# A change to a kernel

A Trainium2 kernel in raw Bass. Each change is traced through the code before it is run; then its result is given, and at the end why.

## The inputs

From the reference program:

~~~python
kernel_name = 'mk_cond_resid_d1_seqx_r2_bba3f0'
_drawn_inputs = setup_inputs
def setup_inputs(seed: int=0):
    np.random.seed(seed)
    _w = jnp.asarray
    def _rec_inputs():
        import jax
        import jax.numpy as jnp
        _rk = jax.random.key(seed)
        x = -0.000125 + 0.9999 * jax.random.normal(jax.random.fold_in(_rk, 1), (16, 512, 512), jnp.float32)
        _lenS = 512 - jax.random.randint(jax.random.fold_in(_rk, 7), (16,), 0, max(1, 512 // 4) + 1, jnp.int32)
        _lenS2 = 512 - jax.random.randint(jax.random.fold_in(_rk, 8), (16,), 0, max(1, 512 // 4) + 1, jnp.int32)
        cond_1024 = -0.00493535 + 1.00056 * jax.random.normal(jax.random.fold_in(_rk, 11), (16, 512), jnp.float32)
        return (x, cond_1024)
    x, cond_1024 = _rec_inputs()
    def _L0_cond_setup():
        import jax, jax.numpy as jnp
        import numpy as np
        import math
        N, T, D, H = (64, 256, 512, 512)
        key = jax.random.key(seed)
        k1, k2, k3, k4 = jax.random.split(key, 4)
        x = jax.random.normal(k1, (N, T, D), dtype=jnp.float32)
        h0 = jax.random.normal(k2, (N, H), dtype=jnp.float32)
        Wx = jax.random.normal(k3, (D, 4 * H), dtype=jnp.float32) / math.sqrt(D)
        Wh = jax.random.normal(k4, (H, 4 * H), dtype=jnp.float32) / math.sqrt(H)
        b = jnp.zeros((4 * H,), dtype=jnp.float32)
        return {'x': x, 'h0': h0, 'Wx': Wx, 'Wh': Wh, 'b': b}
    _L0_cond_all = _L0_cond_setup()
    _L0_cond_in = {k: v for k, v in _L0_cond_all.items() if k in ('Wx', 'Wh', 'b')}
    del _L0_cond_all
    return {'x': x, 'cond_1024': cond_1024, 'L0_cond_Wx': _L0_cond_in['Wx'], 'L0_cond_Wh': _L0_cond_in['Wh'], 'L0_cond_b': _L0_cond_in['b']}
def setup_inputs(seed=0):
    import zlib
    import numpy as np
    out = dict(_drawn_inputs(seed))
    spreads = {'L0_cond_b': (0.0, 0.1)}
    factors = {}
    for name, (base, spread) in spreads.items():
        noise = np.random.default_rng([zlib.crc32(name.encode()), seed]).standard_normal(out[name].shape)
        drawn = base * np.exp(spread * noise) if base else spread * noise
        out[name] = jnp.asarray(drawn.astype(out[name].dtype))
    for name, factor in factors.items():
        out[name] = (out[name] * factor).astype(out[name].dtype)
    return out
~~~

## The kernel

This version passes the check below.

~~~python
from contextlib import ExitStack
import concourse.bass as bass
from concourse import mybir
ALU = mybir.AluOpType
ACT = mybir.ActivationFunctionType
AX = mybir.AxisListType
F32 = mybir.dt.float32
F16 = mybir.dt.float16
BF16 = mybir.dt.bfloat16
I32 = mybir.dt.int32
TINY = 2.0 ** -60
H_SCALE = 2.0 ** 13
G, Q, C, B = 4, 4, 4, 16
NG = 2
CHUNK = 16
QUARTER = 4
QUARTERS = CHUNK // QUARTER
PE_LOW = 3
LATE_PAIRS = {0: 4, 5: 5, 6: 6, 9: 7}
GATE_ORDER = (3, 1, 0, 2)
def lstm_kernel(nc, x, h0, wx, wh, bias, out):
    P, T = out.shape[0], out.shape[1]
    F = C * B
    CHUNKS = T // CHUNK
    HALF = CHUNK // 2
    GL = 256
    assert P == 128 and T % CHUNK == 0 and CHUNKS >= 2 and x.shape[1] == T // 2
    with ExitStack() as ctx:
        def sb(name, shape, dt):
            return ctx.enter_context(nc.sbuf_tensor(name, shape, dt))
        def psum(name, shape, dt):
            return ctx.enter_context(nc.psum_tensor(name, shape, dt))
        def sem(name):
            return ctx.enter_context(nc.semaphore(name))
        w32 = {k: sb(f"{k}32", [128, C, NG * Q, GL], F32) for k in ("wx", "wh")}
        w_high = {k: sb(f"{k}_high", [128, C, NG * Q, GL], F16) for k in ("wx", "wh")}
        w_low = {k: sb(f"{k}_low", [128, C, NG * Q, GL], F16) for k in ("wx", "wh")}
        b_rows = sb("b_rows", [128, NG, GL], F32)
        h0_feat = sb("h0_feat", [128, C, B], F32)
        ones = sb("ones", [128, 128], F32)
        ones_16 = sb("ones_16", [128, 512], BF16)
        diagonal = sb("diagonal", [128, 128], I32)
        minus_unit = sb("minus_unit", [128, 128], F16)
        wx_units = [sb(f"wx_unit{k}", [128, 128], F32) for k in range(2)]
        wx_tops = sb("wx_tops", [128, C + 1], F32)
        wh_tops = sb("wh_tops", [128, C + 1], F32)
        h0_top = sb("h0_top", [128, 1], F32)
        tops = sb("tops", [128, 3], F32)
        exponents = sb("exponents", [128, 3], I32)
        scale_bits = sb("scale_bits", [128, 3], I32)
        inverse_bits = sb("inverse_bits", [128, 3], I32)
        wx_scale, wh_scale, h0_scale = (scale_bits[:, n:n + 1].bitcast(F32) for n in range(3))
        wx_inverse, wh_inverse = (inverse_bits[:, n:n + 1].bitcast(F32) for n in range(2))
        half_scale = sb("half_scale", [128, 2], F32)
        top_scale = sb("top_scale", [128, 1], F32)
        one_gate = sb("one_gate", [128, 1], F32)
        h0_cap = sb("h0_cap", [128, 1], F32)
        factors = sb("factors", [128, 2], F32)
        h0_scaling = sb("h0_scaling", [128, 1], F32)
        one_two = sb("one_two", [128, 2], F32)
        step_shares = sb("step_shares", [128, 2], F32)
        step_inverse = sb("step_inverse", [128, 2], F32)
        mask_base = sb("mask_base", [128, 2], F32)
        x_tops = sb("x_tops", [128, QUARTERS + 1], F32)
        x_top = sb("x_top", [128, 1], BF16)
        x_exponent = sb("x_exponent", [128, 1], I32)
        x_scale_bits = sb("x_scale_bits", [128, 1], I32)
        acc_scale = sb("acc_scale", [128, 1], F32)
        acc_inverse = sb("acc_inverse", [128, 1], I32)
        first_inverse = sb("first_inverse", [128, 2], F32)
        scales = [sb(f"scales{i}", [128, 2], F32) for i in range(2)]
        masks = [sb(f"masks{i}", [128, 2], F32) for i in range(2)]
        x_ring = [sb(f"x_ring{i}", [128, CHUNK // 2, 2 * F], F32) for i in range(2)]
        x_halves = sb("x_halves", [128, CHUNK // 2, C, 2, 2 * B], F16)
        step_mask = sb("step_mask", [128, 2], F32)
        out_ring = [sb(f"out_ring{i}", [128, HALF, F], F32) for i in range(2)]
        h_halves = [sb(f"h_halves{i}", [128, C, 3, B], F16) for i in range(2)]
        h_feat = [sb(f"h_feat{i}", [128, C, B], F32) for i in range(2)]
        turned = [sb(f"turned{n}", [128, 8, 2, B], F32) for n in range(NG)]
        o_preact = [sb(f"o_preact{n}", [128, 2, B], F32) for n in range(NG)]
        gates = [[sb(f"gates{p}{n}", [128, 5, 2 * B], F32) for n in range(NG)] for p in range(2)]
        products = [sb(f"products{n}", [128, 2, 2 * B], F32) for n in range(NG)]
        acc = [psum(f"acc{p}", [128, NG, 512], F32) for p in range(2)]
        x_accs = psum("x_accs", [128, 2, NG, GL], F32)
        x_acc = [x_accs[:, i] for i in range(2)]
        mailbox = [psum(f"mailbox{n}", [128, 512], F32) for n in range(NG)]
        preact = [mailbox[n][:, 0:96].rearrange("p (k b) -> p k b", b=B) for n in range(NG)]
        cell = [mailbox[n][:, 128:128 + 2 * B] for n in range(NG)]
        wx_sums = mailbox[0][:, 256:260]
        x_sums = mailbox[1][:, 256:257]
        wh_sums = mailbox[0][:, 260:264]
        spare = mailbox[1][:, 0:512]
        rooms = [acc[p][:].rearrange("p b (q g) -> p b q g", g=GL) for p in range(2)]
        rooms.append(x_accs[:].rearrange("p b n g -> p b n g"))
        room_of = (0, 1, 2, 0, 1, 0)
        room_free = (0, 0, 0, 1, 2, 4)
        cell_tanh = [mailbox[n][:, 480:480 + 2 * B] for n in range(NG)]
        wx_loaded = [sem(f"wx_loaded{c}") for c in range(C)]
        wh_loaded = [sem(f"wh_loaded{c}") for c in range(C)]
        b_loaded = sem("b_loaded")
        h0_loaded = sem("h0_loaded")
        x_loaded = [sem(f"x_loaded{i}") for i in range(2)]
        out_free = [sem(f"out_free{i}") for i in range(2)]
        ones_ready = sem("ones_ready")
        zeroed = sem("zeroed")
        dve_setup = sem("dve_setup")
        tops_ready = sem("tops_ready")
        sums_ready = sem("sums_ready")
        wx_scale_ready = sem("wx_scale_ready")
        wh_scale_ready = sem("wh_scale_ready")
        wx_high_done = sem("wx_high_done")
        wh_high_done = sem("wh_high_done")
        wx_low_done = sem("wx_low_done")
        wx_last_high = sem("wx_last_high")
        wx_last_low = sem("wx_last_low")
        diagonal_ready = sem("diagonal_ready")
        minus_ready = sem("minus_ready")
        units_ready = sem("units_ready")
        low_placed = sem("low_placed")
        wh_low_done = sem("wh_low_done")
        b_ready = sem("b_ready")
        pool_consts = sem("pool_consts")
        h0_scaled = sem("h0_scaled")
        base_ready = sem("base_ready")
        first_x_high = sem("first_x_high")
        inverses_ready = sem("inverses_ready")
        x_tops_done = sem("x_tops_done")
        x_top_ready = sem("x_top_ready")
        x_sum_ready = sem("x_sum_ready")
        x_scale_ready = sem("x_scale_ready")
        scale_step = sem("scale_step")
        x_high_ready = sem("x_high_ready")
        x_ready = sem("x_ready")
        bias_placed = sem("bias_placed")
        x_summed = sem("x_summed")
        acc_filled = sem("acc_filled")
        mask_cleared = sem("mask_cleared")
        mask_ready = sem("mask_ready")
        acc_ready = sem("acc_ready")
        turned_ready = sem("turned_ready")
        preact_ready = sem("preact_ready")
        gates_ready = sem("gates_ready")
        o_preact_ready = [sem(f"o_preact_ready{n}") for n in range(NG)]
        products_ready = sem("products_ready")
        cell_ready = sem("cell_ready")
        cell_kept = sem("cell_kept")
        h_parts_ready = [sem(f"h_parts_ready{n}") for n in range(NG)]
        h_high_ready = sem("h_high_ready")
        h_feat_ready = sem("h_feat_ready")
        h_ready = sem("h_ready")
        out_ready = sem("out_ready")
        block = ctx.enter_context(nc.Block())
        @block.sync
        def _(sp):
            for c in range(C):
                sp.dma_start(w32["wx"][:, c, 0:Q], wx[:, c, 0:Q]).then_inc(wx_loaded[c], 16)
            sp.dma_start(x_ring[0][:], x[:, 0:CHUNK // 2, :]).then_inc(x_loaded[0], 16)
            for c in range(C):
                sp.dma_start(w32["wh"][:, c, 0:Q], wh[:, c, 0:Q]).then_inc(wh_loaded[c], 16)
            sp.wait_ge(wh_loaded[C - 1], 32)
            sp.dma_start(x_ring[1][:], x[:, CHUNK // 2:CHUNK, :]).then_inc(x_loaded[1], 16)
            for first in range(0, T, QUARTER):
                chunk, at = divmod(first, CHUNK)
                half, slot = divmod(at, HALF)
                if first + QUARTER == T:
                    continue
                sp.wait_ge(out_ready, first + QUARTER)
                sp.dma_start(out[:, first:first + QUARTER, :], out_ring[half][:, slot:slot + QUARTER]).then_inc(out_free[half], 16)
                if chunk + 2 < CHUNKS:
                    ahead = first // 2 + CHUNK
                    sp.dma_start(x_ring[chunk % 2][:, at // 2:at // 2 + QUARTER // 2], x[:, ahead:ahead + QUARTER // 2, :])\
                        .then_inc(x_loaded[chunk % 2], 16)
            for begin, end in ((T - QUARTER, T - 1), (T - 1, T)):
                sp.wait_ge(out_ready, end)
                sp.dma_start(out[:, begin:end, :], out_ring[1][:, begin % HALF:begin % HALF + end - begin]).then_inc(out_free[1], 16)
            sp.wait_ge(out_free[0], 32 * CHUNKS + 1)
            sp.wait_ge(out_free[1], 32 * CHUNKS + 17)
        @block.gpsimd
        def _(pool):
            pool.memset(ones[:], 1.0).then_inc(ones_ready, 1)
            pool.memset(ones_16[:], 1.0).then_inc(ones_ready, 1)
            pool.iota(diagonal[:], [[1, 128]], base=0, channel_multiplier=-1).then_inc(diagonal_ready, 1)
            for p in range(2):
                pool.memset(h_halves[p][:], 0.0).then_inc(zeroed, 1)
                for n in range(NG):
                    pool.memset(gates[p][n][:], 0.0).then_inc(zeroed, 1)
            for half in range(2):
                pool.memset(out_ring[half][:], 0.0).then_inc(out_free[half], 1)
            for k in range(2):
                pool.memset(one_two[:, k:k + 1], 1.0 + k).then_inc(pool_consts, 1)
                pool.memset(step_shares[:, k:k + 1], (1.0 + k) / H_SCALE).then_inc(pool_consts, 1)
            for parity in range(2):
                pool.memset(step_mask[:, parity:parity + 1], parity).then_inc(mask_cleared, 1)
            pool.wait_ge(mask_cleared, 2)
            for j in range(Q):
                for parity in range(2):
                    pool.memset(step_mask[32 * j:32 * j + B, parity:parity + 1], 1 - parity).then_inc(mask_ready, 1)
            pool.wait_ge(mask_ready, 2 * Q)
            for half in range(2):
                pool.wait_ge(out_free[half], 1)
            pool.wait_ge(units_ready, 2)
            for cols, scale in ((slice(0, 64), scale_bits[:, 0:1].bitcast(F32)), (slice(64, GL), half_scale[:, 0:1])):
                pool.tensor_scalar(w_high["wx"][:, C - 1, :, cols], w32["wx"][:, C - 1, :, cols], scale, None, ALU.mult)\
                    .then_inc(wx_last_high, 1)
            pool.wait_ge(b_loaded, 16)
            pool.tensor_scalar(b_rows[:, :, 64:GL], b_rows[:, :, 64:GL], 0.5, None, ALU.mult).then_inc(b_ready, 1)
            pool.wait_ge(scale_step, 4)
            pool.tensor_scalar(x_halves[:, 0:2, :, 0, :], x_ring[0][:, 0:2, :].rearrange("p t (c b) -> p t c b", b=2 * B),
                               scales[0][:, 0:1], None, ALU.mult).then_inc(first_x_high, 1)
            pool.wait_ge(zeroed, 6)
            pool.wait_ge(h0_scaled, 1)
            pool.tensor_scalar(h_halves[1][:, :, 1, :], h0_feat[:], h0_scaling[:], None, ALU.mult).then_inc(h_high_ready, NG)
            pool.wait_ge(pool_consts, 4)
            pool.tensor_scalar(mask_base[:], step_mask[:], wh_scale, H_SCALE, ALU.mult, ALU.mult).then_inc(base_ready, 1)
            pool.tensor_scalar(step_inverse[:], step_shares[:], wh_inverse, None, ALU.mult).then_inc(inverses_ready, 1)
            pool.wait_ge(scale_step, 5)
            pool.tensor_scalar(first_inverse[:], one_two[:], acc_inverse[:].bitcast(F32), None, ALU.mult).then_inc(inverses_ready, 1)
            pool.wait_ge(base_ready, 1)
            pool.tensor_scalar(masks[0][:], mask_base[:], acc_inverse[:].bitcast(F32), None, ALU.mult).then_inc(x_scale_ready, 1)
            for t in range(T):
                pool.wait_ge(turned_ready, NG * t + 1)
                pool.tensor_tensor(o_preact[0][:], turned[0][:, 6:8, 0, :], turned[0][:, 6:8, 1, :], ALU.add)\
                    .then_inc(o_preact_ready[0], 1)
        @block.scalar
        def _(act):
            for c in range(C):
                act.dma_start(w32["wx"][:, c, Q:], wx[:, c, Q:]).then_inc(wx_loaded[c], 16)
            act.dma_start(h0_feat[:], h0).then_inc(h0_loaded, 16)
            for c in range(C):
                act.dma_start(w32["wh"][:, c, Q:], wh[:, c, Q:]).then_inc(wh_loaded[c], 16)
            act.dma_start(b_rows[:], bias).then_inc(b_loaded, 16)
            act.wait_ge(ones_ready, 2)
            act.activation(one_gate[:], ones[:, 0:1], ACT.Sigmoid)
            def high_of_w(k, n, c, done):
                act.activation(w_high[k][:, c, :, 0:64], w32[k][:, c, :, 0:64], ACT.Copy, scale=scale_bits[:, n:n + 1].bitcast(F32))
                act.activation(w_high[k][:, c, :, 64:GL], w32[k][:, c, :, 64:GL], ACT.Copy, scale=half_scale[:, n:n + 1])\
                    .then_inc(done, 1)
            def high_of_x(chunk, q):
                two = slice(QUARTER // 2 * q, QUARTER // 2 * (q + 1))
                act.activation(x_halves[:, two, :, 0, :], x_ring[chunk % 2][:, two, :].rearrange("p t (c b) -> p t c b", b=2 * B),
                               ACT.Copy, scale=scales[chunk % 2][:, 0:1]).then_inc(x_high_ready, 1)
            first_rescale = [act.alloc_register(f"first_rescale{k}") for k in range(2)]
            rescale = [act.alloc_register(f"rescale{k}") for k in range(2)]
            b_scale = [act.alloc_register(f"b_scale{p}") for p in range(2)]
            def place_bias(pair):
                act.activation(x_acc[pair % 2], b_rows[:], ACT.Copy, scale=b_scale[2 * pair // CHUNK % 2]).then_inc(bias_placed, 1)
            def fill(t):
                mask = masks[t // CHUNK % 2] if t > 0 else step_mask
                act.activation(acc[t % 2][:, :, 0:GL], x_acc[t // 2 % 2], ACT.Copy, scale=mask[:, t % 2:t % 2 + 1])\
                    .then_inc(acc_filled, 1)
            def take_low(k):
                c, n = divmod(k, NG)
                act.wait_ge(low_placed, k + 1)
                act.activation(w_low["wx"][:, c, n * Q:(n + 1) * Q].rearrange("p (b q) g -> p b q g", q=2), rooms[room_of[k]], ACT.Copy)\
                    .then_inc(wx_low_done, 1)
            act.wait_ge(wx_scale_ready, 1)
            high_of_w("wx", 0, 0, wx_high_done)
            high_of_w("wx", 0, 1, wx_high_done)
            take_low(0)
            high_of_w("wx", 0, 2, wx_high_done)
            take_low(1)
            take_low(2)
            take_low(3)
            act.wait_ge(wh_scale_ready, 1)
            high_of_w("wh", 1, 0, wh_high_done)
            take_low(4)
            high_of_w("wh", 1, 1, wh_high_done)
            act.wait_ge(scale_step, 4)
            act.reg_load(b_scale[0], scales[0][0:1, 1:2].bitcast(I32))
            act.wait_ge(b_ready, 1)
            act.wait_ge(wx_low_done, 3)
            place_bias(0)
            take_low(5)
            high_of_w("wh", 1, 2, wh_high_done)
            act.wait_ge(mask_ready, 2 * Q)
            act.wait_ge(x_summed, 1)
            act.wait_ge(wx_low_done, 2 * PE_LOW)
            fill(0)
            high_of_w("wh", 1, 3, wh_high_done)
            place_bias(1)
            act.wait_ge(x_loaded[0], 16)
            high_of_x(0, 1)
            act.wait_ge(inverses_ready, 2)
            for k in range(2):
                act.reg_load(first_rescale[k], first_inverse[0:1, k:k + 1].bitcast(I32))
                act.reg_load(rescale[k], step_inverse[0:1, k:k + 1].bitcast(I32))
            act.wait_ge(x_scale_ready, 1)
            for t in range(T):
                par = t % 2
                chunk, at = divmod(t, CHUNK)
                if t % 2 == 1 and t + 3 < T:
                    act.wait_ge(acc_filled, t + 1)
                    place_bias((t + 3) // 2)
                if t + 1 < T:
                    if t % 2 == 1:
                        act.wait_ge(x_summed, (t + 1) // 2 + 1)
                    fill(t + 1)
                def three_gates(n):
                    act.wait_ge(preact_ready, NG * t + n + 1)
                    act.activation(gates[par][n][:, 1:4, :], preact[n].rearrange("p (g c) b -> p g (c b)", c=2), ACT.Tanh,
                                   scale=(rescale if t > 0 else first_rescale)[0]).then_inc(gates_ready, 1)
                def last_gate(n):
                    act.wait_ge(o_preact_ready[n], t + 1)
                    act.activation(gates[par][n][:, 4, :], o_preact[n][:].rearrange("p c b -> p (c b)"), ACT.Sigmoid,
                                   scale=(rescale if t > 0 else first_rescale)[1]).then_inc(h_parts_ready[n], 1)
                def tanh_of_cell(n):
                    act.wait_ge(cell_ready, NG * t + n + 1)
                    act.activation(cell_tanh[n], cell[n], ACT.Tanh, scale=0.5)\
                        .then_inc(h_parts_ready[n], 1)
                three_gates(0)
                last_gate(0)
                three_gates(1)
                tanh_of_cell(0)
                last_gate(1)
                tanh_of_cell(1)
                if chunk == 0 and at in (0, 1):
                    high_of_x(chunk, at + 2)
                if at in (12, 13, 14, 15) and chunk + 1 < CHUNKS:
                    if at == 12:
                        act.wait_ge(x_scale_ready, chunk + 2)
                        act.reg_load(b_scale[(chunk + 1) % 2], scales[(chunk + 1) % 2][0:1, 1:2].bitcast(I32))
                        act.wait_ge(x_loaded[(chunk + 1) % 2], 16 + 16 * QUARTERS * ((chunk + 1) // 2))
                    high_of_x(chunk + 1, at - 12)
        @block.tensor
        def _(pe):
            def keep_busy(times):
                for _ in range(times):
                    pe.matmul(spare, ones_16[:, 0:128], ones_16[:], start=True, stop=True, skip_group_check=True)
            pe.wait_ge(ones_ready, 2)
            for k, times in ((1, 8), (2, 9), (3, 2)):
                pe.wait_ge(wx_loaded[k], 32)
                keep_busy(times)
            pe.wait_ge(tops_ready, 1)
            pe.matmul(wx_sums[:, 0:1], ones[:], tops[:, 0:1], start=True, stop=True).then_inc(sums_ready, 1)
            keep_busy(4)
            def sum_wh_tops():
                pe.wait_ge(tops_ready, 2)
                pe.matmul(wh_sums[:, 1:3], ones[:], tops[:, 1:3], start=True, stop=True).then_inc(sums_ready, 1)
            def place_low(k):
                c, n = divmod(k, NG)
                room = rooms[room_of[k]]
                if room_free[k] > 0:
                    pe.wait_ge(wx_low_done, room_free[k])
                for unit, cols in enumerate((slice(0, 64), slice(64, GL))):
                    for b in range(2):
                        q = n * Q + 2 * b
                        if (k, unit, b) == (4, 1, 0):
                            sum_wh_tops()
                        pe.matmul(room[:, b, :, cols], wx_units[unit][:], w32["wx"][:, c, q:q + 2, cols], start=unit == 0, stop=False,
                                  skip_group_check=True)
                pe.wait_ge(wx_high_done, c + 1)
                for b in range(2):
                    q = n * Q + 2 * b
                    last = pe.matmul(room[:, b], minus_unit[:], w_high["wx"][:, c, q:q + 2], start=False, stop=True, skip_group_check=True)
                last.then_inc(low_placed, 1)
            pe.wait_ge(minus_ready, 1)
            pe.wait_ge(units_ready, 2)
            for k in range(3):
                place_low(k)
            pe.wait_ge(x_top_ready, 1)
            pe.matmul(x_sums, ones_16[:, 0:128], x_top[:], start=True, stop=True).then_inc(x_sum_ready, 1)
            for k in range(3, 2 * PE_LOW):
                place_low(k)
            def input_part(pair, of):
                for c in of:
                    for half, w in ((0, w_high["wx"]), (1, w_high["wx"]), (0, w_low["wx"])):
                        for j in range(Q):
                            last = pe.matmul(x_acc[pair % 2][32 * j:32 * j + 32], x_halves[:, pair % (CHUNK // 2), c, half],
                                             w[:, c].rearrange("p (n q) g -> p q n g", q=Q)[:, j],
                                             start=False, stop=False, skip_group_check=True)
                return last
            def recurrent_low(par, n, of):
                for c in of:
                    for j in range(Q):
                        pe.matmul(acc[par][32 * j:32 * j + 32, n, 0:GL], h_halves[1 - par][:, c, 0:2], w_low["wh"][:, c, n * Q + j],
                                  start=False, stop=False, skip_group_check=True)
            def recurrent_high(par, n, of):
                for c in of:
                    for j in range(Q):
                        last = pe.matmul(acc[par][32 * j:32 * j + 32, n, 0:GL], h_halves[1 - par][:, c, 1:3], w_high["wh"][:, c, n * Q + j],
                                         start=False, stop=c == C - 1, skip_group_check=True)
                return last
            pe.wait_ge(scale_step, 1)
            keep_busy(6)
            pe.wait_ge(zeroed, 6)
            pe.wait_ge(x_ready, 1)
            pe.wait_ge(bias_placed, 1)
            pe.wait_ge(wx_low_done, 4)
            input_part(0, (0, 1))
            pe.wait_ge(wx_last_low, 1)
            input_part(0, (3,))
            pe.wait_ge(wx_low_done, 2 * PE_LOW)
            input_part(0, (2,)).then_inc(x_summed, 1)
            keep_busy(3)
            pe.wait_ge(acc_filled, 1)
            pe.wait_ge(h_ready, 3)
            for c in range(C):
                if c == C - 1:
                    pe.wait_ge(bias_placed, 2)
                    input_part(1, (0,))
                pe.wait_ge(wh_low_done, c + 1)
                recurrent_low(0, 0, (c,))
                first = recurrent_high(0, 0, (c,))
                recurrent_low(0, 1, (c,))
                second = recurrent_high(0, 1, (c,))
                if c in (1, 2):
                    keep_busy(2)
                if c == C - 1:
                    first.then_inc(acc_ready, 1)
                    second.then_inc(acc_ready, 1)
            for t in range(T):
                par = t % 2
                chunk, at = divmod(t, CHUNK)
                if t > 0:
                    pe.wait_ge(h_high_ready, NG * t + 1)
                    recurrent_low(par, 0, (0, 1))
                    recurrent_low(par, 1, (0, 1))
                    pe.wait_ge(h_ready, 3 * t + 1)
                    recurrent_high(par, 0, (0, 1))
                    pe.wait_ge(h_high_ready, NG * t + 2)
                    recurrent_low(par, 0, (2, 3))
                    pe.wait_ge(h_ready, 3 * t + 2)
                    recurrent_high(par, 0, (2,))
                    pe.wait_ge(h_ready, 3 * t + 3)
                    recurrent_high(par, 0, (3,)).then_inc(acc_ready, 1)
                    recurrent_high(par, 1, (0, 1))
                    recurrent_low(par, 1, (2, 3))
                    recurrent_high(par, 1, (2, 3)).then_inc(acc_ready, 1)
                if at == 6 and chunk + 1 < CHUNKS:
                    pe.wait_ge(x_top_ready, chunk + 2)
                    pe.matmul(x_sums, ones_16[:, 0:128], x_top[:], start=True, stop=True).then_inc(x_sum_ready, 1)
                if t + 1 < T:
                    pair = (t + 3) // 2
                    if 2 * pair >= T:
                        pe.wait_ge(acc_filled, t + 2)
                    elif t % 2 == 1:
                        if t == 1:
                            pe.wait_ge(x_ready, 2)
                        if at == 13:
                            pe.wait_ge(x_ready, QUARTERS + 2 + CHUNK // 2 * chunk + 1)
                        pe.wait_ge(bias_placed, pair + 1)
                        input_part(pair, (0,))
                        pe.wait_ge(acc_filled, t + 2)
                        input_part(pair, (1,))
                    else:
                        input_part(pair, (1, 2) if t == 0 else (2,))
                        pe.wait_ge(acc_filled, t + 2)
                        input_part(pair, (3,)).then_inc(x_summed, 1)
        @block.vector
        def _(dve):
            count = [0]
            def then(ins):
                count[0] += 1
                ins.then_inc(dve_setup, 1)
                dve.wait_ge(dve_setup, count[0])
            def exponents_of(sums, a, b):
                then(dve.tensor_scalar(exponents[:, a:b], sums[:, a:b].bitcast(I32), 0x7F800000, None, ALU.bitwise_and))
            def scales_and_inverses_of(a, b):
                count[0] += 1
                dve.tensor_scalar(scale_bits[:, a:b], exponents[:, a:b], -1.0, float((127 + 14 + 127) << 23), ALU.mult, ALU.add)\
                    .then_inc(dve_setup, 1)
                dve.tensor_scalar(inverse_bits[:, a:b], exponents[:, a:b], float(-(14 << 23)), None, ALU.add).then_inc(dve_setup, 1)
                dve.wait_ge(dve_setup, count[0])
                count[0] += 1
            def low_of_w(k, n, c, done):
                dve.scalar_tensor_tensor(w_low[k][:, c, :, 0:64], w32[k][:, c, :, 0:64], scale_bits[:, n:n + 1].bitcast(F32),
                                         w_high[k][:, c, :, 0:64], ALU.mult, ALU.subtract)
                dve.scalar_tensor_tensor(w_low[k][:, c, :, 64:GL], w32[k][:, c, :, 64:GL], half_scale[:, n:n + 1],
                                         w_high[k][:, c, :, 64:GL], ALU.mult, ALU.subtract).then_inc(done, 1)
            dve.wait_ge(diagonal_ready, 1)
            dve.tensor_scalar(minus_unit[:], diagonal[:], 0.0, -1.0, ALU.is_equal, ALU.mult).then_inc(minus_ready, 1)
            for tops_of, column in ((wx_tops, C), (wh_tops, C), (x_tops, QUARTERS)):
                count[0] += 1
                dve.memset(tops_of[:, column:], TINY / 128).then_inc(dve_setup, 1)
            for c in range(C):
                dve.wait_ge(wx_loaded[c], 32)
                count[0] += 1
                dve.tensor_reduce(wx_tops[:, c:c + 1], w32["wx"][:, c], AX.XY, ALU.max, apply_absolute_value=True)\
                    .then_inc(dve_setup, 1)
            dve.wait_ge(dve_setup, count[0])
            dve.tensor_reduce(tops[:, 0:1], wx_tops[:], AX.X, ALU.max).then_inc(tops_ready, 1)
            dve.wait_ge(x_loaded[0], 16)
            dve.tensor_reduce(x_tops[:, 2:3], x_ring[0][:, 0:CHUNK // 4], AX.XY, ALU.max, apply_absolute_value=True)\
                .then_inc(x_tops_done, 1)
            dve.wait_ge(sums_ready, 1)
            exponents_of(wx_sums, 0, 1)
            scales_and_inverses_of(0, 1)
            dve.tensor_scalar(half_scale[:, 0:1], wx_scale, 0.5, None, ALU.mult).then_inc(wx_scale_ready, 1)
            dve.tensor_scalar(wx_units[0][:], diagonal[:], 0.0, wx_scale, ALU.is_equal, ALU.mult).then_inc(units_ready, 1)
            dve.wait_ge(wx_scale_ready, 1)
            dve.tensor_scalar(wx_units[1][:], diagonal[:], 0.0, half_scale[:, 0:1], ALU.is_equal, ALU.mult).then_inc(units_ready, 1)
            dve.tensor_reduce(x_tops[:, 3:4], x_ring[0][:, CHUNK // 4:], AX.XY, ALU.max, apply_absolute_value=True)\
                .then_inc(x_tops_done, 1)
            dve.wait_ge(h0_loaded, 16)
            count[0] += 1
            dve.tensor_reduce(h0_top[:], h0_feat[:], AX.XY, ALU.max, apply_absolute_value=True).then_inc(dve_setup, 1)
            dve.wait_ge(x_tops_done, 2)
            dve.tensor_reduce(x_top[:], x_tops[:, 2:QUARTERS + 1], AX.X, ALU.max).then_inc(x_top_ready, 1)
            dve.wait_ge(dve_setup, count[0])
            count[0] += 1
            dve.tensor_scalar(tops[:, 2:3], h0_top[:], TINY / 128, None, ALU.max).then_inc(dve_setup, 1)
            for c in range(C):
                dve.wait_ge(wh_loaded[c], 32)
                count[0] += 1
                dve.tensor_reduce(wh_tops[:, c:c + 1], w32["wh"][:, c], AX.XY, ALU.max, apply_absolute_value=True)\
                    .then_inc(dve_setup, 1)
            dve.wait_ge(dve_setup, count[0])
            dve.tensor_reduce(tops[:, 1:2], wh_tops[:], AX.X, ALU.max).then_inc(tops_ready, 1)
            def x_exponent_of(top):
                dve.tensor_scalar(x_exponent[:], top.bitcast(I32), 0x7F800000, None, ALU.bitwise_and).then_inc(scale_step, 1)
            def x_scale_of():
                dve.tensor_scalar(x_scale_bits[:], x_exponent[:], -1.0, float((127 + 14 + 127) << 23), ALU.mult, ALU.add)\
                    .then_inc(scale_step, 1)
            def acc_scale_of(cap):
                dve.tensor_scalar(acc_scale[:], x_scale_bits[:].bitcast(F32), wx_scale, cap[:], ALU.mult, ALU.min)\
                    .then_inc(scale_step, 1)
            def scales_of(par):
                dve.tensor_scalar(scales[par][:], factors[:], acc_scale[:], None, ALU.mult).then_inc(scale_step, 1)
            def acc_inverse_of():
                dve.tensor_scalar(acc_inverse[:], acc_scale[:].bitcast(I32), -1.0, float(254 << 23), ALU.mult, ALU.add)\
                    .then_inc(scale_step, 1)
            def masks_of(par):
                dve.tensor_scalar(masks[par][:], mask_base[:], acc_inverse[:].bitcast(F32), None, ALU.mult).then_inc(x_scale_ready, 1)
            dve.wait_ge(x_sum_ready, 1)
            x_exponent_of(x_sums)
            dve.tensor_copy(factors[:, 0:1], wx_inverse)
            dve.wait_ge(scale_step, 1)
            x_scale_of()
            dve.memset(factors[:, 1:2], 1.0)
            dve.wait_ge(sums_ready, 2)
            exponents_of(wh_sums, 1, 3)
            scales_and_inverses_of(1, 3)
            dve.tensor_scalar(half_scale[:, 1:2], wh_scale, 0.5, None, ALU.mult).then_inc(wh_scale_ready, 1)
            then(dve.tensor_scalar(h0_cap[:], h0_scale, H_SCALE, wh_scale, ALU.min, ALU.mult))
            dve.wait_ge(scale_step, 2)
            acc_scale_of(h0_cap)
            dve.tensor_scalar(top_scale[:], wh_scale, H_SCALE, None, ALU.mult)
            dve.wait_ge(scale_step, 3)
            scales_of(0)
            dve.tensor_scalar(h0_scaling[:], acc_scale[:], wh_inverse, None, ALU.mult).then_inc(h0_scaled, 1)
            acc_inverse_of()
            dve.wait_ge(wx_last_high, 2)
            low_of_w("wx", 0, C - 1, wx_last_low)
            def low_of_x(q):
                two = slice(QUARTER // 2 * q, QUARTER // 2 * (q + 1))
                halves = x_halves[:, two].rearrange("p t c s b -> p (t c) s b")
                dve.scalar_tensor_tensor(halves[:, :, 1, :], x_ring[0][:, two, :].rearrange("p t (c b) -> p (t c) b", b=2 * B),
                                         scales[0][:, 0:1], halves[:, :, 0, :], ALU.mult, ALU.subtract).then_inc(x_ready, 1)
            def low_of_x_pair(chunk, pair):
                halves = x_halves[:, pair]
                dve.wait_ge(x_high_ready, QUARTERS * chunk + pair // 2)
                dve.scalar_tensor_tensor(halves[:, :, 1, :], x_ring[chunk % 2][:, pair, :].rearrange("p (c b) -> p c b", b=2 * B),
                                         scales[chunk % 2][:, 0:1], halves[:, :, 0, :], ALU.mult, ALU.subtract).then_inc(x_ready, 1)
            dve.wait_ge(scale_step, 4)
            dve.wait_ge(first_x_high, 1)
            low_of_x(0)
            for c in range(C):
                dve.wait_ge(wh_high_done, c + 1)
                low_of_w("wh", 1, c, wh_low_done)
                if c == 0:
                    dve.wait_ge(h_high_ready, NG)
                    dve.wait_ge(h0_scaled, 1)
                    dve.scalar_tensor_tensor(h_halves[1][:, :, 2, :], h0_feat[:], h0_scaling[:], h_halves[1][:, :, 1, :],
                                             ALU.mult, ALU.subtract).then_inc(h_ready, 3)
            dve.wait_ge(x_high_ready, 1)
            low_of_x(1)
            for t in range(T):
                par = t % 2
                chunk, at = divmod(t, CHUNK)
                later = (chunk + 1) % 2
                nth = [NG * t + n + 1 for n in range(NG)]
                def turn(n):
                    dve.wait_ge(acc_ready, nth[n])
                    dve.transpose(turned[n][:].rearrange("p g s b -> p (g s b)"), acc[par][:, n, 0:GL]).then_inc(turned_ready, 1)
                def add_three(n):
                    dve.wait_ge(turned_ready, nth[n])
                    dve.tensor_tensor(preact[n], turned[n][:, 0:6, 0, :], turned[n][:, 0:6, 1, :], ALU.add)\
                        .then_inc(preact_ready, 1)
                def add_last(n):
                    dve.tensor_tensor(o_preact[n][:], turned[n][:, 6:8, 0, :], turned[n][:, 6:8, 1, :], ALU.add)\
                        .then_inc(o_preact_ready[n], 1)
                def gate_products(n):
                    dve.wait_ge(gates_ready, nth[n])
                    dve.scalar_tensor_tensor(products[n][:], gates[par][n][:, 2:4, :], 1.0, gates[par][n][:, 0:2, :],
                                             ALU.add, ALU.mult).then_inc(products_ready, 1)
                def new_cell(n):
                    dve.wait_ge(products_ready, nth[n])
                    dve.scalar_tensor_tensor(cell[n], products[n][:, 0, :], 0.5, products[n][:, 1, :],
                                             ALU.mult, ALU.add).then_inc(cell_ready, 1)
                def keep_cell(n):
                    dve.scalar_tensor_tensor(gates[1 - par][n][:, 0, :], products[n][:, 0, :], 0.5, products[n][:, 1, :],
                                             ALU.mult, ALU.add).then_inc(cell_kept, 1)
                def high_of_h(n):
                    og, ct = (k.rearrange("p (c b) -> p c b", b=B) for k in (gates[par][n][:, 4, :], cell_tanh[n]))
                    dve.wait_ge(h_parts_ready[n], 2 * (t + 1))
                    dve.scalar_tensor_tensor(h_halves[par][:, 2 * n:2 * n + 2, 1, :], og, H_SCALE, ct, ALU.mult, ALU.mult)\
                        .then_inc(h_high_ready, 1)
                def full_h(n):
                    og, ct = (k.rearrange("p (c b) -> p c b", b=B) for k in (gates[par][n][:, 4, :], cell_tanh[n]))
                    dve.scalar_tensor_tensor(h_feat[par][:, 2 * n:2 * n + 2, :], og, H_SCALE, ct, ALU.mult, ALU.mult)\
                        .then_inc(h_feat_ready, 1)
                def low_of_h(first, blocks, kept):
                    cs = slice(first, first + blocks)
                    dve.wait_ge(h_feat_ready, NG * t + kept)
                    dve.tensor_tensor(h_halves[par][:, cs, 2, :], h_feat[par][:, cs, :], h_halves[par][:, cs, 1, :], ALU.subtract)\
                        .then_inc(h_ready, 1)
                turn(0)
                add_three(0)
                turn(1)
                gate_products(0)
                if at == 6 and chunk + 1 < CHUNKS:
                    dve.wait_ge(x_sum_ready, chunk + 2)
                add_three(1)
                new_cell(0)
                add_last(1)
                gate_products(1)
                if t + 1 < T:
                    high_of_h(0)
                new_cell(1)
                if t + 1 == T:
                    dve.wait_ge(h_parts_ready[0], 2 * (t + 1))
                full_h(0)
                if t + 1 < T:
                    keep_cell(0)
                    low_of_h(0, 2, 1)
                    high_of_h(1)
                    full_h(1)
                    keep_cell(1)
                    low_of_h(2, 1, 2)
                    low_of_h(3, 1, 2)
                    dve.wait_ge(cell_kept, NG * (t + 1))
                else:
                    dve.wait_ge(h_parts_ready[1], 2 * (t + 1))
                    full_h(1)
                    dve.wait_ge(h_feat_ready, NG * (t + 1))
                half, slot = divmod(at, HALF)
                if slot == 0:
                    dve.wait_ge(out_free[half], 32 * chunk + 1)
                x_now = x_ring[chunk % 2][:, at // 2, :].rearrange("p (c s b) -> p c s b", s=2, b=B)[:, :, at % 2, :]
                dve.scalar_tensor_tensor(out_ring[half][:, slot, :].rearrange("p (c b) -> p c b", b=B), h_feat[par][:],
                                         1 / H_SCALE, x_now, ALU.mult, ALU.add).then_inc(out_ready, 1)
                if at in LATE_PAIRS:
                    low_of_x_pair(chunk, LATE_PAIRS[at])
                if chunk + 1 == CHUNKS:
                    continue
                if at in (1, 2, 3, 4):
                    if at == 1:
                        dve.wait_ge(x_loaded[later], 16 + 16 * QUARTERS * ((chunk + 1) // 2))
                    q = at - 1
                    dve.tensor_reduce(x_tops[:, q:q + 1], x_ring[later][:, QUARTER // 2 * q:QUARTER // 2 * (q + 1), :], AX.XY, ALU.max,
                                      apply_absolute_value=True).then_inc(x_tops_done, 1)
                elif at == 5:
                    dve.wait_ge(x_tops_done, QUARTERS * (chunk + 1) + 2)
                    dve.tensor_reduce(x_top[:], x_tops[:], AX.X, ALU.max).then_inc(x_top_ready, 1)
                elif at == 6:
                    x_exponent_of(x_sums)
                elif at == 7:
                    dve.wait_ge(scale_step, 5 * chunk + 6)
                    x_scale_of()
                elif at == 8:
                    dve.wait_ge(scale_step, 5 * chunk + 7)
                    acc_scale_of(top_scale)
                elif at == 10:
                    dve.wait_ge(scale_step, 5 * chunk + 8)
                    scales_of(later)
                    acc_inverse_of()
                elif at == 11:
                    if chunk == 0:
                        dve.wait_ge(base_ready, 1)
                    dve.wait_ge(scale_step, 5 * chunk + 10)
                    masks_of(later)
                elif at in (12, 13, 14, 15):
                    low_of_x_pair(chunk + 1, at - 12)
def kernel(**inputs):
    import numpy as np
    from concourse import bacc
    from concourse.bass_utils import run_bass_kernel_spmd
    nc = bacc.Bacc("TRN2", target_bir_lowering=False, num_devices=1)
    x = np.asarray(inputs["x"])
    T = x.shape[1]
    def features_first(a):
        return a.reshape(B, -1, Q, C, 32).transpose(2, 4, 1, 3, 0).reshape(128, -1, C * B)
    def weight_tiles(w):
        w = w.reshape(Q, C, 32, G, Q, NG, 2, 32)[:, :, :, GATE_ORDER]
        return w.transpose(0, 2, 1, 5, 4, 3, 6, 7).reshape(128, C, NG * Q, 256)
    def bias_rows(b):
        rows = b.reshape(G, Q, NG, 2, 32)[list(GATE_ORDER)].transpose(1, 2, 0, 3, 4).reshape(Q, 1, NG, 256)
        return rows.repeat(2 * B, axis=1).reshape(128, NG, 256)
    laid = {
        "x": features_first(x).reshape(128, T // 2, 2, C, B).transpose(0, 1, 3, 2, 4).reshape(128, T // 2, 2 * C * B),
        "h0": features_first(np.asarray(inputs["cond_1024"])[:, None]).reshape(128, C, B),
        "wx": weight_tiles(np.asarray(inputs["L0_cond_Wx"])),
        "wh": weight_tiles(np.asarray(inputs["L0_cond_Wh"])),
        "b": bias_rows(np.asarray(inputs["L0_cond_b"])),
    }
    arrays, args = {}, []
    for name, a in laid.items():
        a = np.ascontiguousarray(a)
        arrays[f"in_{name}"] = a
        args.append(nc.dram_tensor(f"in_{name}", a.shape, mybir.dt.from_np(a.dtype), kind="ExternalInput").ap())
    args.append(nc.dram_tensor("out_0", (128, T, C * B), F32, kind="ExternalOutput").ap())
    lstm_kernel(nc, *args)
    r = run_bass_kernel_spmd(nc, [arrays], core_ids=[0])
    y = np.asarray(r.results[0]["out_0"])
    return np.ascontiguousarray(y.reshape(Q, 32, T, C, B).transpose(4, 2, 0, 3, 1).reshape(B, T, Q * C * 32))
~~~

## The check

Each version is built for the chip and then run in the instruction-level simulator with its race detector on. The run must end, and the outputs must be finite and agree with the reference within bounds. A version can fail by a data race, a semaphore race, a deadlock, NaN or inf, wrong values, a read of memory that it has not written, or a refusal by the build. The simulator fills memory that was never written with NaN and refuses most reads of bytes that still belong to an earlier tile.

## Change 1, to the kernel above

~~~diff
--- before.py
+++ after.py
@@ -204,12 +204,6 @@
                     .then_inc(wx_last_high, 1)
             pool.wait_ge(b_loaded, 16)
             pool.tensor_scalar(b_rows[:, :, 64:GL], b_rows[:, :, 64:GL], 0.5, None, ALU.mult).then_inc(b_ready, 1)
-            pool.wait_ge(scale_step, 4)
-            pool.tensor_scalar(x_halves[:, 0:2, :, 0, :], x_ring[0][:, 0:2, :].rearrange("p t (c b) -> p t c b", b=2 * B),
-                               scales[0][:, 0:1], None, ALU.mult).then_inc(first_x_high, 1)
-            pool.wait_ge(zeroed, 6)
-            pool.wait_ge(h0_scaled, 1)
-            pool.tensor_scalar(h_halves[1][:, :, 1, :], h0_feat[:], h0_scaling[:], None, ALU.mult).then_inc(h_high_ready, NG)
             pool.wait_ge(pool_consts, 4)
             pool.tensor_scalar(mask_base[:], step_mask[:], wh_scale, H_SCALE, ALU.mult, ALU.mult).then_inc(base_ready, 1)
             pool.tensor_scalar(step_inverse[:], step_shares[:], wh_inverse, None, ALU.mult).then_inc(inverses_ready, 1)
@@ -264,8 +258,14 @@
             act.wait_ge(wh_scale_ready, 1)
             high_of_w("wh", 1, 0, wh_high_done)
             take_low(4)
+            act.wait_ge(x_loaded[0], 16)
+            act.wait_ge(scale_step, 4)
+            act.activation(x_halves[:, 0:2, :, 0, :], x_ring[0][:, 0:2, :].rearrange("p t (c b) -> p t c b", b=2 * B),
+                           ACT.Copy, scale=scales[0][:, 0:1]).then_inc(first_x_high, 1)
+            act.wait_ge(zeroed, 6)
+            act.wait_ge(h0_scaled, 1)
+            act.activation(h_halves[1][:, :, 1, :], h0_feat[:], ACT.Copy, scale=h0_scaling[:]).then_inc(h_high_ready, NG)
             high_of_w("wh", 1, 1, wh_high_done)
-            act.wait_ge(scale_step, 4)
             act.reg_load(b_scale[0], scales[0][0:1, 1:2].bitcast(I32))
             act.wait_ge(b_ready, 1)
             act.wait_ge(wx_low_done, 3)
~~~

### Trace

1. Hunk one (Pool): removes waits `scale_step` 4, `zeroed` 6, `h0_scaled` 1, plus the writes of `x_halves[:, 0:2, :, 0, :]` (inc `first_x_high`) and `h_halves[1][:, :, 1, :]` (inc `h_high_ready` by 2). Hunk two (ScalarE): adds waits `x_loaded[0]` 16, `scale_step` 4, `zeroed` 6, `h0_scaled` 1 and both writes as Copy activations, between `take_low(4)` and `high_of_w("wh", 1, 1, ...)`; the old `scale_step` 4 wait there goes.

2. Are the new ScalarE operands legal? Both have SBUF fp32 inputs and F16 SBUF outputs, with [128,1] SBUF scale operands, a form the Trainium skill's ScalarE page gives. Shapes match: 2x4x32 on both sides for x and 4x16 for h0. The copies compute scale times input, rounded to F16, as Pool did.

3. Who writes what they read? `scales[0]` comes from `scales_of(0)`, the fourth `scale_step` increment; increments 1 to 4 are chained by DVE waits 1, 2, 3, so value 4 names it. `h0_scaling` carries `h0_scaled`. `h0_feat` came by DMA, and DVE waited `h0_loaded` 16 before the work leading to `h0_scaled`. The memset of `h_halves[1]` is inside `zeroed` 6 (2 x 3 increments). These reads and the overwrite are covered.

4. Can the new position deadlock? `scale_step` 4 needs `sums_ready` 2, which PE emits inside `place_low(4)`, after `wx_low_done` 2. ScalarE has already passed `wh_scale_ready`, which itself needs `sums_ready` 2. DVE reaches `scales_of(0)` and `h0_scaled` without waiting on `first_x_high` or the later `wh_high_done` values. Its next wait, `wx_last_high` 2, comes from Pool, which needs only `units_ready` and earlier work. Then `first_x_high` 1 arrives from ScalarE. No cycle.

5. Do the consumers still count correctly? `low_of_x(0)` waits `first_x_high` 1; the h0 low part waits `h_high_ready` 2, all given by one activation. At t=0 DVE adds two, and PE waits 3 and 4 at t=1. A middle step t=100 waits 201 and 202; the last, t=511, waits 1023 and 1024, met by 2 + 2 x 511 increments. These hold.

6. What did the removed Pool waits also cover? The instructions behind them on Pool are:
`pool.wait_ge(pool_consts, 4)`
`pool.tensor_scalar(mask_base[:], step_mask[:], wh_scale, H_SCALE, ...)`
`pool.tensor_scalar(step_inverse[:], step_shares[:], wh_inverse, ...)`
`wh_scale` is `scale_bits[:, 1:2]` and `wh_inverse` is `inverse_bits[:, 1:2]`. Both are written by DVE in `scales_and_inverses_of(1, 3)`, before `acc_scale_of(h0_cap)` and `scales_of(0)`. Formerly `scale_step` 4 placed Pool behind them.

7. Does any remaining Pool wait do so? Before `mask_base` Pool holds: `mask_cleared`, `mask_ready`, `out_free` 1, `units_ready` 2, `b_loaded` 16, `pool_consts` 4. `units_ready` 2 is raised after `scales_and_inverses_of(0, 1)`, column 0 only. `b_loaded` is a DMA, and `pool_consts` is Pool's own. `scale_step` 5 stands after both reads, so it protects only `first_inverse` and `masks[0]`. DVE has no wait on Pool that would put the column 1 write after the reads either. So the read of columns 1 and the DVE write are unordered in both directions.

8. Which side is likely first? After `b_loaded`, Pool has only 384 elements of `b_rows` per partition to scale. DVE must finish the reductions of wh (2048 elements for each c, 1x mode), PE must sum, and DVE must derive the exponents. Pool can well read first, finding never-written bytes: NaN in `mask_base` and `step_inverse`, then in ScalarE's `rescale` register and `masks[0]`. That damage depends on timing; the missing ordering does not.

9. Remaining reads on Pool: `acc_inverse` keeps `scale_step` 5. ScalarE's `reg_load` of `scales[0]` keeps the earlier `scale_step` 4 wait in its own stream. `place_bias(0)` keeps `b_ready`. Clean.

10. Weighing: the unordered pair on `scale_bits[:, 1:2]` (and `inverse_bits[:, 1:2]`) between Pool and DVE exists on every schedule. An uninitialised read or NaN is its possible consequence. The race detector is expected to report a data race at `mask_base`.

Verdict before the run: it fails with a data race (chance of passing: 4 in 100).

### Result

The version read memory that it had not written, or went out of bounds.

~~~text
RuntimeError: Attempt to read data for sbuf tensor scale_bits (id: 25) accessed memory that's uninitialized
~~~

## Trying a fix

Steps 6 to 8 found it: the uninitialized `scale_bits` in the message matches column 1, read as `wh_scale` for `mask_base`. The removed `scale_step` 4 wait also covered `inverse_bits` column 1, read for `step_inverse`. One restored wait ahead of `pool_consts` 4 mends both reads.

~~~diff
--- before.py
+++ after.py
@@ -205,4 +205,5 @@
             pool.wait_ge(b_loaded, 16)
             pool.tensor_scalar(b_rows[:, :, 64:GL], b_rows[:, :, 64:GL], 0.5, None, ALU.mult).then_inc(b_ready, 1)
+            pool.wait_ge(scale_step, 4)
             pool.wait_ge(pool_consts, 4)
             pool.tensor_scalar(mask_base[:], step_mask[:], wh_scale, H_SCALE, ALU.mult, ALU.mult).then_inc(base_ready, 1)
~~~

Count 4 of `scale_step` comes from `scales_of(0)`, after DVE's wait inside `then(...)` on `h0_cap` has counted both column 1 writes. Pool scales its share of `w_high` before the wait, so DVE's wait for `wx_last_high` 2 closes no cycle. Both copies stay on ScalarE with their own waits. The remaining risk is a fault in the moved copies that the early stop hid; steps 2 to 5 and their counts hold. Chance of passing: 94 in 100.

The patched version passed the check.

The pass confirms that one restored wait before `mask_base` is enough, and no second fault shows; the patched version was not run on a chip. The patch cures the order for `mask_base` and `step_inverse` and keeps both copies on ScalarE. It takes back one removed line and holds both reads until `scales_of(0)` is done, later than column 1 strictly needs. By the code, moving `pool.wait_ge(scale_step, 5)` ahead of `mask_base` would also do.

## Why change 1 failed

The Trainium skill's architecture page says that engines run in parallel and synchronise only through semaphores, so a chip could take stale bytes into masks and rescale factors. Before the change, the `h0_scaled` 1 wait stood ahead of these reads on Pool as well as `scale_step` 4, and DVE raises both counts after it has waited for its column 1 writes. The change took both off Pool.

The trace in hindsight. Steps 6 and 7 found the cause. The wrong step is 10: "The race detector is expected to report a data race at `mask_base`". It ranked the certain missing order above its consequence, the early read.

Step 8 had already shown that Pool can well read first. No earlier line writes column 1 of `scale_bits`, so such a read meets unwritten bytes, and the check refuses it. Step 8 also followed the value on as NaN into `mask_base` and ScalarE's `rescale`; the simulator stopped at the read.

The patched version keeps the moved copies and passes, which bears out steps 2 to 5. `h_high_ready` does reach 2 + 2 x 511 = 1024.

To carry over. When a block moves to another engine with its waits, list every later read and write on the old engine that those waits covered. If the lost order put the read behind the first write of the bytes it takes, and the reader has clearly less work ahead of it than the writer, forecast an unwritten read rather than a race report.
